# A change to a kernel

A Trainium2 kernel in raw Bass. Each change is traced through the code before it is run; then its result is given, and at the end why.

## The inputs

From the reference program:

~~~python
kernel_name = 'mk_decoder_preln_d1_seqx_r4_df1a2f'
~~~

The reference program's inputs, by name, type and shape:

~~~text
x: float32 [2, 512, 1024]
ctx_4096: float32 [2, 1024, 1024]
L0_attn_Wq: float32 [4096, 1024]
L0_attn_Wk_down: float32 [256, 1024]
L0_attn_Wv_down: float32 [256, 1024]
L0_attn_Wk_up: float32 [1024, 256]
L0_attn_Wv_up: float32 [1024, 256]
L0_attn_Wo: float32 [1024, 4096]
L0_xattn_x1_scale: float32 [1]
L0_xattn_x1_zp: float32 [1]
L0_xattn_x2_scale: float32 [1]
L0_xattn_x2_zp: float32 [1]
L0_ffn_A_w: float32 [512, 1024]
L0_ffn_B_w: float32 [1024, 512]
L0_ffn_Wq_w: float32 [16, 1024]
L0_ffn_keys: float32 [64, 16]
~~~

## The kernel

This version passes the check below. Parts that the changes do not touch are left out, as marked.

~~~python
from contextlib import ExitStack
import concourse.bass as bass
from concourse import mybir
ALU = mybir.AluOpType
ACT = mybir.ActivationFunctionType
F32 = mybir.dt.float32
F16 = mybir.dt.float16
BF16 = mybir.dt.bfloat16
P = 128
BATCH, SEQ, DIM = 2, 512, 1024
TOK = BATCH * SEQ
TT = TOK // P
KT = DIM // P
HEADS, KV_HEADS, HD = 32, 8, 128
GROUP = HEADS // KV_HEADS
LAT = HD // 4
QT = SEQ // P
HALF = 512
CTX_K, CTX_N = 1024, 1024
EXPERTS, RANK, TOP_K, ROUTER = 64, 8, 16, 16
# ... lines 21 to 23 left out
S_H = 2.0 ** 8
# ... lines 25 to 29 left out
S_P = 2.0 ** 8
S_O = 2.0 ** 6
LAT_OUT = S_LAT / (S_H * S_W)
K_OUT = S_K / (S_LAT * S_W)
V_OUT = S_V / (S_LAT * S_W)
Q_OUT = S_Q / (S_H * S_W)
# ... lines 36 to 39 left out
S_AT = {3: 0, 2: 4 * P, 0: 7 * P, 1: 8 * P}
# ... lines 41 to 43 left out
O_AT = {q: (QT - 1 - q) * P for q in range(QT)}
PV_BANK = 5
WO_BANK = (6, 7)
DOWN_BANK = (4, 5, 6, 7)
PAIRS = TT // 2
S_Z = 2.0 ** 4
Z_OUT = S_Z / (S_H * S_W)
ROUTER_OUT = 1.0 / (S_H * S_W)
FFN_OUT = (32 / TOP_K) / (S_Z * S_W)
ROUND = 2.0 ** 23
CENTRE = 128.0
QMAX = 255.0
TAKEN = -3.0e38
CTX_CHUNKS = BATCH * CTX_K // P
TURN_BANK = 0
X_BANK = (1, 2)
H_BANK = (3, 4)
Z_BANK = 5
SMALL_BANK = 6
ZT_BANK = 7
COLUMN_BANK = (3, 4)
SECOND_X_BANK = (Z_BANK, ZT_BANK)
def x_banks(t):
# ... lines 67 to 72 stand in the diff
LEAD = 2
LAG = 2
PAIR_UNITS = 4
DOWN = 4
H_BLOCK = {"B11": 0, "B21": 1, "B22": 2, "T4": 3, "T1": 4, "T2": 5, "T3": 6}
RIGHT = ("B11", "T2", "B21", "T3", "T1", "T4", "B22")
SUMS = ((1, 0, 1), (2, 0, 0), (3, 1, 2), (4, 2, 0), (4, 1, 1), (5, 2, 2), (6, 1, 1))
STEP_SUMS = ((0,), (1, 2), (3, 4, 5), (6,))
UNIT_ORDER = (0, 3, 2, 1)
UNIT_SUM = {0: 1, 3: 3, 2: 5, 1: 6}
STEP_UNITS = ((), (0,), (3, 2), (1,))
STEP_PRODUCTS = ((0, 1), (2, 3), (4, 5), (6,))
BLOCK_SLOT = (0, 1, 2, 3, 0, 1, 2)
A11, A12, A21, A22 = range(4)
Q_BANK = (4, 3)
CYCLES = 2 * KV_HEADS - 1
SUM_TMP = 3
T_ORDER = (("T1", 0, 3), ("T2", 1, 5), ("T4", 2, 7), ("T3", 3, 10))
T_OPS = 10
KV_ORDER = tuple(range(1, KV_HEADS)) + (0,)
KV_USES = (("k", 0), ("v", 0), ("k", 1), ("v", 1))
# ... lines 94 to 122 left out
def decoder_layer(nc, x, ctx_in, wq, wdown, wup, wo, a_w, b_w, router_w, keys, quant, ctx_whole, b_whole, kv_whole, out):
# ... lines 124 to 128 left out
    with ctx:
        ps = ctx.enter_context(nc.psum_tensor("ps", [P, 8, HALF], F32))
        x_sb = sb("x_sb", [P, TT, DIM], F32)
# ... lines 132 to 134 left out
        wq_in = sb("wq_in", [P, 4, HALF], F32)
        wq_sb = sb("wq_sb", [P, 4, 2, HALF], F16)
# ... lines 137 to 150 left out
        stats = sb("stats", [P, 3 * TT, 2, 6], F32)
        mean_var = sb("mean_var", [P, 3 * TT, 2], F32)
        var_eps = sb("var_eps", [P, 3 * TT], F32)
        rstd0 = sb("rstd0", [P, 3 * TT], F32)
        rstd1 = sb("rstd1", [P, 3, 3 * TT], F32)
# ... lines 156 to 158 left out
        b_out = sb("b_out", [P, 2, HALF], F16)
# ... lines 160 to 166 left out
        both_scales = sb("both_scales", [P, 1], F32)
# ... lines 168 to 172 left out
        h3_bias = sb("h3_bias", [P, TT], F32)
# ... lines 174 to 184 left out
        b_parts = (flat(h_b[:, 6:7, :, :, :]).rearrange("p (g n) -> p g n", n=HALF),
                   o_t[:, 0:2, :, :].rearrange("p a b c -> p (a b c)").rearrange("p (g n) -> p g n", n=HALF))
# ... lines 187 to 198 left out
        z_t = q_t[:, 2:4, :, :].rearrange("p a b c -> p a b c")
        h3 = (k_t[:, :, :].rearrange("p a b -> p (a b)").bitcast(F32),
              v_sb[:, :, :, :, :].rearrange("p a b c d -> p (a b c d)").bitcast(F32))
        h3_t = wq_sb[:, :, :, :].rearrange("p a b c -> p (a b c)").rearrange("p (t m n) -> p t m n", t=2, m=2)
# ... lines 203 to 264 left out
        x_folded = sem("x_folded")
        rstd3_done = sem("rstd3_done")
        x_qt_copied = sem("x_qt_copied")
        h3_hi = sem("h3_hi")
# ... lines 269 to 272 left out
        zt_hi = sem("zt_hi")
# ... lines 274 to 277 left out
        x_added = sem("x_added")
        h3_done = sem("h3_done")
        h3_lo = sem("h3_lo")
# ... lines 281 to 283 left out
        zt_lo = sem("zt_lo")
        out_done = sem("out_done")
        x_turned = sem("x_turned")
        column_done = sem("column_done")
        x_done = sem("x_done")
# ... lines 289 to 293 left out
        out_full = sem("out_full")
# ... lines 295 to 311 left out
        def latent_views(b, hp, half, j):
            bank = ps[:, DOWN_BANK[hp], :]
            src = bank[64 * half:64 * half + 64, :].rearrange("p (t i j) -> p i j t", i=4, j=2)[:, :, j, :]
            at = b * SEQ + 64 * (2 * hp + half)
            return src, [lat[64 * j:64 * j + 64, part, :, at:at + 64] for part in range(2)]
# ... lines 317 to 320 left out
        def _(sp):
            sp.dma_start(x_sb[:, 0, :], x[0]).then_inc(x_loaded[0], 16)
            for n in range(DOWN):
                sp.dma_start(x_sb[:, n + 1, :], x[n + 1]).then_inc(x_loaded[n + 1], 16)
                sp.dma_start(down_in[:, n, :], wdown[n]).then_inc(down_loaded[n], 16)
            for t in range(DOWN + 1, TT):
                sp.dma_start(x_sb[:, t, :], x[t]).then_inc(x_loaded[t], 16)
# ... lines 328 to 333 left out
            def load_wq(place, head):
                half = place % 2
                sp.dma_start(wq_in[:, place, :], wq[head][:, half * HALF:(half + 1) * HALF]).then_inc(wq_loaded[place], 16)
# ... lines 337 to 370 left out
            def load_b(g):
                load_side(g, 1, side_in[:, 0:HALF], b_w[g])
# ... lines 373 to 385 left out
            def load_b_part(part):
# ... lines 387 to 391 left out
                sp.dma_start(b_parts[part], b_whole[:, :, part * HALF:(part + 1) * HALF].rearrange("g p n -> p g n"))\
# ... lines 393 to 401 left out
            def turn(g, n):
# ... lines 403 to 412 left out
            def group(g):
                first, last = kind_of(g) == "first", kind_of(g) == "last"
                for u in range(UNITS):
                    if not (first and u == 0):
# ... lines 417 to 421 left out
                        turn(g, u - 1)
# ... lines 423 to 470 left out
            turn(KV_HEADS - 1, UNITS - 1)
# ... lines 472 to 474 left out
            for t in range(TT):
                sp.wait_ge(out_done, 2 * t + 2)
                sp.dma_start(out[t], x_sb[:, t, :]).then_inc(stored, 16)
            sp.wait_ge(stored, 16 * TT)
        @block.gpsimd
        def _(pool):
# ... lines 481 to 494 left out
            def part_sums(n):
# ... lines 496 to 500 left out
                chain = ((0, hi(b12), ALU.subtract, hi(b11)), (0, None, ALU.add, lo(b12)), (0, None, ALU.subtract, lo(b11)),
                         (1, hi(b22), ALU.subtract, q_tmp[:, 0, :]), (1, None, ALU.add, lo(b22)),
                         (2, hi(b21), ALU.subtract, q_tmp[:, 1, :]), (2, None, ALU.add, lo(b21)),
                         (3, hi(b22), ALU.subtract, hi(b12)), (3, None, ALU.add, lo(b22)), (3, None, ALU.subtract, lo(b12)))
                for i, (place, left_, op, right) in enumerate(chain):
# ... lines 506 to 510 left out
                    at = q_tmp[:, place, :]
                    nc.gpsimd.tensor_tensor(at, at if left_ is None else left_, right, op).then_inc(t_op, 1)
# ... lines 513 to 515 left out
            def wq_sum_1(m):
# ... lines 517 to 522 left out
                nc.gpsimd.tensor_tensor(q_tmp[:, SUM_TMP, :], wq_in[:, A21, :], wq_in[:, A22, :], ALU.add)\
# ... lines 524 to 552 left out
            def add_chunk(g, n, b):
                pool.wait_ge(side_read, SIDE * g + 2 * n + 1)
                pool.sem_inc(pool_passed)
                at = ctx_sum[:, b, :]
                nc.gpsimd.tensor_tensor(at, at, side_out[:, n, :], ALU.add).then_inc(ctx_summed, 1)
                pool.wait_ge(ctx_summed, 2 * g + n + 2)
                pool.sem_inc(pool_passed)
            def group(g, b):
                last = kind_of(g) == "last"
                for u in range(UNITS):
# ... lines 563 to 565 left out
                    for q in range(QT):
                        at = prob[:, u % 2, S_AT[q]:S_AT[q] + (q + 1) * P]
                        ins = nc.gpsimd.tensor_scalar(at, at, row_inv[:, u % 2, q:q + 1], S_P, ALU.mult, ALU.mult)
                    ins.then_inc(prob_normed, 1)
                    if u % PAIR_UNITS == 0 and not (last and u >= PAIR_UNITS):
                        wq_sum_4(m)
                    if u % PAIR_UNITS == 2 and not last:
                        wq_sum_1(m + 1)
                    if u % PAIR_UNITS == 3 and not last:
                        wq_sum_2(m + 1)
                    if u == 1:
                        clip(2 * g)
                    if u == 3:
                        add_chunk(g, 0, b)
                    if u == 6:
                        clip(2 * g + 1)
                    if u == 7:
                        add_chunk(g, 1, b)
            with pool.Fori(0, KV_HEADS // 2) as g:
                group(g, 0)
            with pool.Fori(KV_HEADS // 2, KV_HEADS - 1) as g:
# ... lines 587 to 594 stand in the diff
                        nc.gpsimd.tensor_tensor(rstd0[:, k * TT + t:k * TT + t + 1], var_eps[:, k * TT + t:k * TT + t + 1],
                                                minus_half[:, :], ALU.pow).then_inc(pow_done, 1)
        @block.scalar
        def _(act):
            def split_hi(dst, src, signal, scale):
                nc.scalar.activation(dst, src, ACT.Copy, scale=scale).then_inc(signal, 1)
            def block_split(i, place, slot):
                split_hi(wq_sb[:, slot, 0, :], place, wq_hi, S_W)
            def block(i, g, u, step):
                m = 2 * g + u // PAIR_UNITS
                behind = None if i < 2 or not (kind_of(g) == "first" and u < PAIR_UNITS) else True
                if i == 2:
                    act.wait_ge(wq_loaded[A12], 16 * m + 32)
                    if behind:
                        act.wait_ge(gen_done, 2 * DOWN + 28 + PLAIN_Q)
                    else:
                        act.wait_ge(prod_done, 7 * m)
                    place = wq_in[:, A12, :]
                if i == 3:
                    act.wait_ge(wq_summed, 4 * m + 2)
                    if not behind:
# ... lines 616 to 652 left out
            def columns_hi(t):
                for j in range(2):
                    act.wait_ge(ln_turned, 2 * t + j + 1)
                    split_hi(h_block(t // QT, j)[:, 0, :, t % QT * P:(t % QT + 1) * P],
                             ps[:, 2 * (t % 2) + j, :].rearrange("p (k n) -> p k n", k=4), ht_hi, S_H)
            def latent_hi(b, hp):
                act.wait_ge(gen_done, b * DOWN + hp + 1)
                for half in range(2):
                    for j in range(2):
                        src, (hi, _) = latent_views(b, hp, half, j)
                        ins = nc.scalar.activation(hi, src, ACT.Copy, scale=LAT_OUT)
                ins.then_inc(gen_hi, 1)
            def ln1_apply(t):
# ... lines 666 to 668 left out
                nc.scalar.activation(hn[:, t % 2, :], x_sb[:, t, :], ACT.Identity, bias=ln_bias[:, t:t + 1],
                                     scale=rstd1[:, 2, t:t + 1]).then_inc(ln_done, 1)
# ... lines 671 to 744 left out
            def b_split(g):
# ... lines 746 to 748 left out
                split_hi(b_out[:, 0, :], side_in[:, 0:HALF], side_hi, S_W)
# ... lines 750 to 778 left out
            def exponentials(g, n):
                act.wait_ge(scores_read, UNITS * g + n + 1)
                for q in range(QT):
                    at = prob[:, n % 2, S_AT[q]:S_AT[q] + (q + 1) * P]
                    ins = nc.scalar.activation(at, at, ACT.Exp, bias=neg_max[:, n % 2, q:q + 1],
                                               scale=SOFTMAX, accum_out=row_sum[:, n % 2, q:q + 1])
                ins.then_inc(exp_done, 1)
# ... lines 786 to 829 left out
            wo_split(KV_HEADS - 1, 3)
            for n in range(UNITS - LAG, UNITS):
                o_split(KV_HEADS - 1, n)
            def scale_rows(t):
                act.wait_ge(ln2_done, t + 1)
                if t >= 2:
                    act.wait_ge(x_rounded, t - 1)
                nc.scalar.activation(hn[:, t % 2, :], x_sb[:, t, :], ACT.Identity, bias=x_bias[:, t:t + 1],
                                     scale=x_scale[:, 1, t:t + 1]).then_inc(x_affine, 1)
            def sum_rows(t):
                act.wait_ge(x_rounded, t + 1)
                nc.scalar.activation(side_out[:, t % 2, :], x_q[:, t % 2, :], ACT.Identity, scale=shift_scaled[:, 1:2],
                                     accum_out=row_term[:, t:t + 1]).then_inc(row_summed, 1)
            act.wait_ge(ctx_stored, 16 * CTX_CHUNKS)
            act.wait_ge(ctx_summed, CTX_CHUNKS + 1)
            for t in range(STEPS_AHEAD):
                scale_rows(t)
            def copy_turned(t):
                act.wait_ge(x_turned, t + 1)
                nc.scalar.activation(x_qt[:, t % 2, :], ps[:, TURN_BANK, :].bitcast(BF16), ACT.Copy).then_inc(x_qt_copied, 1)
            copy_turned(0)
# ... lines 851 to 856 stand in the diff
                    act.wait_ge(r_done, t + 1)
                    nc.scalar.activation(r_q[:, t % 2, :], ps[0:2 * ROUTER, SMALL_BANK, R_COL:R_COL + P], ACT.Copy,
                                         scale=ROUTER_OUT).then_inc(r_copied, 1)
                if 0 <= i < TT:
                    act.wait_ge(rstd3_done, i + 1)
                    if i >= 2:
                        act.wait_ge(h3_turned, 2 * (i - 1))
                    nc.scalar.activation(h3[i % 2], x_sb[:, i, :], ACT.Identity, bias=h3_bias[:, i:i + 1],
                                         scale=rstd1[:, 2, 2 * TT + i:2 * TT + i + 1]).then_inc(h3_done, 1)
                if 1 <= i and i + 1 < TT:
                    copy_turned(i + 1)
                if 0 <= i - 1 < TT:
                    t = i - 1
                    act.wait_ge(s_done, t + 1)
                    nc.scalar.activation(score[:, t % 2, :], ps[:, SMALL_BANK, S_COL:S_COL + EXPERTS], ACT.Copy)\
                        .then_inc(s_copied, 1)
                    act.wait_ge(best_done, t + 1)
                    nc.scalar.activation(weight[:, t % 2, :], score[:, t % 2, :], ACT.Exp, bias=neg_best[:, t % 2:t % 2 + 1])\
# ... lines 875 to 882 stand in the diff
                        if j == 0 and i >= 2:
                            act.wait_ge(z_done, i - 1)
                        split_hi(h3_t[:, i % 2, 0, j * HALF:(j + 1) * HALF], ps[:, H_BANK[j], :], h3_hi, S_H)
                if 0 <= i - 1 < TT:
                    t = i - 1
                    act.wait_ge(z_turned, t + 1)
                    split_hi(z_t[:, t % 2, 0, :], ps[:, ZT_BANK, :], zt_hi, 1.0)
        @block.vector
        def _(dve):
            newtons = [0]
            def link(ins):
                newtons[0] += 1
                ins.then_inc(newton, 1)
                dve.wait_ge(newton, newtons[0])
            def split_lo(dst, src, hi, signal, scale):
                nc.vector.scalar_tensor_tensor(dst, src, scale, hi, ALU.mult, ALU.subtract).then_inc(signal, 1)
            variances = [0]
            def ln_stats(k, t):
                n = k * TT + t
# ... lines 902 to 907 stand in the diff
                return variances[0]
            def ln_rstd(k, t, turn):
                n = k * TT + t
                dve.wait_ge(pow_done, turn)
                link(nc.vector.tensor_tensor(rstd1[:, 0, n:n + 1], rstd0[:, n:n + 1], rstd0[:, n:n + 1], ALU.mult))
                link(nc.vector.tensor_scalar(rstd1[:, 1, n:n + 1], rstd1[:, 0, n:n + 1], var_eps[:, n:n + 1], -0.5,
                                             ALU.mult, ALU.mult))
                return nc.vector.scalar_tensor_tensor(rstd1[:, 2, n:n + 1], rstd1[:, 1, n:n + 1], 1.5, rstd0[:, n:n + 1],
                                                      ALU.add, ALU.mult)
            def ln1_rstd(t, turn):
                link(ln_rstd(0, t, turn))
                nc.vector.scalar_tensor_tensor(ln_bias[:, t:t + 1], mean_var[:, t, 0:1], -1.0, rstd1[:, 2, t:t + 1],
                                               ALU.mult, ALU.mult).then_inc(rstd_done, 1)
            def ln1_stats(t):
                dve.wait_ge(x_loaded[t], 16)
                return ln_stats(0, t)
            dve.wait_ge(consts, 6)
            nc.vector.tensor_copy(ident_b[:, :], ident[:, :]).then_inc(newton, 1)
            newtons[0] += 1
            def columns_lo(t):
                for j in range(2):
                    dve.wait_ge(ht_hi, 2 * t + j + 1)
                    hi, lo = (h_block(t // QT, j)[:, part, :, t % QT * P:(t % QT + 1) * P] for part in range(2))
                    split_lo(lo, ps[:, 2 * (t % 2) + j, :].rearrange("p (k n) -> p k n", k=4), hi, ht_lo, S_H)
            def latent_lo(b, hp):
                dve.wait_ge(gen_hi, b * DOWN + hp + 1)
                for half in range(2):
                    for j in range(2):
                        src, (hi, lo) = latent_views(b, hp, half, j)
                        ins = nc.vector.scalar_tensor_tensor(lo, src, LAT_OUT, hi, ALU.mult, ALU.subtract)
                ins.then_inc(gen_read, 1)
            def down_lo(n):
                dve.wait_ge(wo_hi, n + 1)
                split_lo(wo_sb[:, n, 1, :], down_in[:, n, :], wo_sb[:, n, 0, :], wo_lo, S_W)
# ... lines 942 to 957 left out
            def block_split(place, slot, number):
                dve.wait_ge(wq_hi, number)
                split_lo(wq_sb[:, slot, 1, :], place, wq_sb[:, slot, 0, :], wq_lo, S_W)
            def up_split(n):
                dve.wait_ge(up_hi, n + 1)
                split_lo(up[:, n % 2, 1, :], up_in[:, n % 3, :], up[:, n % 2, 0, :], up_lo, S_W)
# ... lines 964 to 969 left out
            split_lo(router_sb[:, :, 1, :], router_in[:, :].rearrange("p (k r) -> p k r", r=ROUTER), router_sb[:, :, 0, :],
                     router_lo, S_W)
            dve.wait_ge(quant_loaded, 16)
            link(nc.vector.reciprocal(inv_scale[:, 0:1], quant_sb[:, 0:1]))
            link(nc.vector.reciprocal(inv_scale[:, 1:2], quant_sb[:, 2:3]))
            link(nc.vector.tensor_tensor(both_scales[:, :], quant_sb[:, 0:1], quant_sb[:, 2:3], ALU.mult))
            for n in range(2):
                link(nc.vector.tensor_scalar(shift[:, n:n + 1], quant_sb[:, 2 * n + 1:2 * n + 2], -1.0, CENTRE,
                                             ALU.mult, ALU.add))
            for n in range(2):
                link(nc.vector.tensor_scalar(shift_scaled[:, n:n + 1], shift[:, n:n + 1], both_scales[:, :], None, ALU.mult))
            link(nc.vector.tensor_scalar(shift_scaled[:, 2:3], shift_scaled[:, 0:1], shift[:, 1:2], float(CTX_K),
                                         ALU.mult, ALU.mult))
            for hp in range(DOWN):
                latent_lo(1, hp)
            def kv_lo(n):
                for i, (kind, b) in enumerate(KV_USES):
# ... lines 987 to 989 left out
                    split_lo(place[:, 1, b * SEQ:(b + 1) * SEQ], ps[:, kv_bank(v), :], place[:, 0, b * SEQ:(b + 1) * SEQ],
                             gen_read, K_OUT if kind == "k" else V_OUT)
            def t_split(n):
                k, (name, place, _) = n // 4, T_ORDER[n % 4]
                dve.wait_ge(t_hi, n + 1)
                split_lo(h_b[:, H_BLOCK[name], 1, k, :], q_tmp[:, place, :], h_b[:, H_BLOCK[name], 0, k, :], t_lo, 1.0)
# ... lines 996 to 1005 left out
            def plain_q(i):
                dve.wait_ge(q_hi, i + 1)
                split_lo(q_t[:, i, 1, :], ps[:, 4 + i, :], q_t[:, i, 0, :], q_lo, Q_OUT)
# ... lines 1009 to 1022 left out
            def combine(g, u, n):
# ... lines 1024 to 1035 left out
                nc.vector.scalar_tensor_tensor(q_tmp[:, dst, :], ps[:, Q_BANK[product % 2], :], Q_OUT, q_tmp[:, src, :],
                                               ALU.mult, ALU.add).then_inc(combined, 1)
            def q_part(g, u, unit):
# ... lines 1039 to 1042 left out
                split_lo(q_t[:, slot, 1, :], q_tmp[:, SUMS[UNIT_SUM[unit]][2], :], q_t[:, slot, 0, :], q_lo, 1.0)
# ... lines 1044 to 1046 left out
            def wo_split(g, n):
                dve.wait_ge(wo_hi, DOWN + 4 * g + n + 1)
                split_lo(wo_sb[:, n % 4, 1, :], wo_in[:, n % 2, :], wo_sb[:, n % 4, 0, :], wo_lo, S_W)
            def wo_add(number, bank, c):
                dve.wait_ge(wo_done, number)
                t, half = c // 2, c % 2
                at = x_sb[:, t, half * HALF:(half + 1) * HALF]
                nc.vector.scalar_tensor_tensor(at, ps[:, bank, :], WO_OUT, at, ALU.mult, ALU.add).then_inc(wo_read, 1)
# ... lines 1055 to 1058 left out
            def maxima(g, u):
                if not (isinstance(g, int) and g == 0 and u < 2):
                    dve.wait_ge(p_lo, UNITS * g + u - 1)
                for i, tiles in enumerate(S_BANKS):
                    dve.wait_ge(scores_done, 3 * (UNITS * g + u) + i + 1)
                    dve.sem_inc(dve_passed)
                    for q in tiles:
                        width = (q + 1) * P
                        at = S_AT[q]
                        ins = nc.vector.tensor_tensor_reduce(
                            prob[:, u % 2, at:at + width],
                            ps[:, at // HALF, at % HALF:at % HALF + width], mask[:, SEQ - width:SEQ],
                            1.0, MASKED, ALU.add, ALU.max, row_max[:, u % 2, q:q + 1])
                ins.then_inc(max_done, 1)
                dve.wait_ge(max_done, UNITS * g + u + 1)
                nc.vector.tensor_scalar(neg_max[:, u % 2, :], row_max[:, u % 2, :], -SOFTMAX, None,
                                        ALU.mult).then_inc(scores_read, 1)
            def p_split(g, n):
                dve.wait_ge(p_hi, UNITS * g + n + 1)
                split_lo(prob_s[:, 1, :], prob[:, n % 2, :], prob_s[:, 0, :], p_lo, 1.0)
            def o_split(g, n):
                b, head = n % 2, n % UNITS // 2
                dve.wait_ge(o_hi, UNITS * g + n + 1)
                split_lo(o_t[:, head, 1, b * SEQ:(b + 1) * SEQ], ps[:, PV_BANK, :],
# ... lines 1083 to 1130 left out
            def column_add(b):
                for j in range(2):
                    dve.wait_ge(column_done, 2 * b + j + 1)
                    nc.vector.tensor_scalar(column_term[:, b, j * HALF:(j + 1) * HALF], ps[:, COLUMN_BANK[j], :],
                                            shift_scaled[:, 0:1], shift_scaled[:, 2:3], ALU.mult, ALU.add)\
                        .then_inc(column_read, 1)
            def last_outputs():
# ... lines 1138 to 1151 left out
                for c in range(WO_CHUNKS):
                    number = LAST_WO + 2 * WO_STEP + c + 1
                    wo_add(number, PAIR1_BANK[c % 8], c)
                    for t in range(STEPS_AHEAD):
                        if c == 2 * t + 1:
                            dve.wait_ge(wo_read, number)
                            turns[t] = quantise_start(t)
                        if c == 4 + 3 * t:
                            quantise_apply(t, turns[t])
                        if c == 6 + 3 * t:
                            quantise_end(t)
            def a_split(n):
                dve.wait_ge(wq_hi, 7 * (CYCLES - 1) + 11 + n + 1)
                split_lo(a_sb[:, 1, n, :], wq_in[:, 2 * (n % 2):2 * (n % 2) + 2, :].rearrange("p a b -> p (a b)"),
                         a_sb[:, 0, n, :], wq_lo, S_W)
            def b_split(g):
                dve.wait_ge(side_hi, g + 1)
                split_lo(b_out[:, 1, :], side_in[:, 0:HALF], b_out[:, 0, :], side_read, S_W)
            def ctx_round(g, n):
# ... lines 1171 to 1174 left out
                nc.vector.tensor_scalar(side_out[:, n, :], side_in[:, :], ROUND, -(ROUND + CENTRE),
                                        ALU.add, ALU.add).then_inc(side_read, 1)
            def quantise_start(t):
                turn = ln_stats(1, t)
                return turn
            def quantise_apply(t, turn):
                n = TT + t
                link(ln_rstd(1, t, turn))
                link(nc.vector.scalar_tensor_tensor(x_scale[:, 0, t:t + 1], rstd1[:, 2, n:n + 1], -1.0, inv_scale[:, 0:1],
                                                    ALU.mult, ALU.mult))
                nc.vector.tensor_tensor(x_scale[:, 1, t:t + 1], rstd1[:, 2, n:n + 1], inv_scale[:, 0:1], ALU.mult)
                nc.vector.scalar_tensor_tensor(x_bias[:, t:t + 1], mean_var[:, n, 0:1], x_scale[:, 0, t:t + 1],
                                               quant_sb[:, 1:2], ALU.mult, ALU.add).then_inc(ln2_done, 1)
            def quantise_end(t):
                at = hn[:, t % 2, :]
                dve.wait_ge(x_affine, t + 1)
                link(nc.vector.tensor_scalar(at, at, QMAX, 0.0, ALU.min, ALU.max))
                if t >= 2:
                    dve.wait_ge(x_turned, t - 1)
                    dve.wait_ge(row_summed, t - 1)
                nc.vector.tensor_scalar(x_q[:, t % 2, :], at, ROUND, -(ROUND + CENTRE), ALU.add, ALU.add)\
                    .then_inc(x_rounded, 1)
            group(0)
            with dve.Fori(1, KV_HEADS - 1) as g:
                group(g)
            group(KV_HEADS - 1)
            last_outputs()
            def fold(t):
                b = t // QT
                dve.wait_ge(x_affine, t + 1)
                dve.wait_ge(row_summed, t + 1)
                dve.wait_ge(column_read, 4)
                nc.vector.scalar_tensor_tensor(x_sb[:, t, :], column_term[:, b, :], row_term[:, t:t + 1], x_sb[:, t, :],
                                               ALU.add, ALU.add).then_inc(x_folded, 1)
            def out_add(t, j):
                at = slice(j * HALF, (j + 1) * HALF)
# ... lines 1211 to 1239 stand in the diff
                    link(nc.vector.max(best[:, t % 2, 0, :], score[:, t % 2, :]))
                    nc.vector.tensor_scalar(neg_best[:, t % 2:t % 2 + 1], best[:, t % 2, 0, 0:1], -1.0, None, ALU.mult)\
                        .then_inc(best_done, 1)
                    link(nc.vector.match_replace(left[:, t % 2, 0, :], best[:, t % 2, 0, :], score[:, t % 2, :], TAKEN))
                    link(nc.vector.max(best[:, t % 2, 1, :], left[:, t % 2, 0, :]))
                    link(nc.vector.match_replace(left[:, t % 2, 1, :], best[:, t % 2, 1, :], left[:, t % 2, 0, :], TAKEN))
                    dve.wait_ge(weighted, t + 1)
                    link(nc.vector.scalar_tensor_tensor(gate[:, t % 2, :], left[:, t % 2, 1, :], TAKEN, weight[:, t % 2, :],
                                                        ALU.is_equal, ALU.mult, accum_out=gate_sum[:, t:t + 1]))
                    dve.wait_ge(z_done, t + 1)
                    if t >= 1:
                        dve.wait_ge(z_turned, t)
                    nc.vector.scalar_tensor_tensor(
                        gated.rearrange("p (e r) -> p e r", r=RANK),
                        ps[:, Z_BANK, :].rearrange("p (e r) -> p e r", r=RANK), Z_OUT,
                        gate[:, t % 2, :].unsqueeze(2).to_broadcast([P, EXPERTS, RANK]), ALU.mult, ALU.mult)\
# ... lines 1256 to 1278 stand in the diff
            def split_product(out_, pairs, start=True, stop=True):
                n = 0
                for lhs, rhs in pairs:
                    for i, j in PASSES:
                        ins = nc.tensor.matmul(out_, lhs(i), rhs(j), start=start and n == 0,
                                               stop=stop and n == 3 * len(pairs) - 1)
                        n += 1
                return ins
            pe.wait_ge(consts, 6)
            def columns(t):
                pe.wait_ge(ln_done, t + 1)
                for j in range(2):
                    if t >= 2:
                        pe.wait_ge(ht_lo, 2 * (t - 2) + j + 1)
                    for k in range(4):
                        at = (4 * j + k) * P
                        ins = nc.tensor.transpose(ps[:, 2 * (t % 2) + j, k * P:(k + 1) * P],
                                                  hn[:, t % 2, at:at + P], ident[:, :])
                    ins.then_inc(ln_turned, 1)
            for t in range(2):
                columns(t)
            for pair in range(PAIRS):
                b, part = pair // 2, pair % 2
                at = part * 2 * P
                for hp in range(DOWN):
# ... lines 1304 to 1311 left out
                    ins = split_product(ps[:, DOWN_BANK[hp], part * 2 * P:(part + 1) * 2 * P],
                                        [(lambda i, k=k: wo_sb[:, hp, i, k * P:(k + 1) * P],
                                          lambda j, k=k: h_block(b, k // 4)[:, j, k % 4, at:at + 2 * P])
                                         for k in range(KT)])
                    if part == 1:
                        ins.then_inc(gen_done, 1)
            def up_part(n, i, which, c):
                at = (2 * which + c) * HD
                return up[:, n % 2, i, at:at + HD]
# ... lines 1321 to 1324 left out
            def v_product(n, b, bank):
                for s in range(QT):
                    at = b * SEQ + s * P
                    ins = split_product(ps[:, bank, s * P:(s + 1) * P],
                                        [(lambda i, c=c: lat[:, i, 2 + c, at:at + P],
                                          lambda j, c=c: up_part(n, j, 1, c)) for c in range(2)])
                return ins
# ... lines 1332 to 1366 left out
            def wo_product(bank, pair, c):
                t, half = c // 2, c % 2
                at = t // QT * SEQ + O_AT[t % QT]
                split_product(ps[:, bank, :],
                              [(lambda i, n=n: o_t[:, n, i, at:at + P],
                                lambda j, n=n: wo_sb[:, n, j, half * HALF:(half + 1) * HALF])
# ... lines 1373 to 1388 left out
            def outputs(g, n):
# ... lines 1390 to 1399 left out
                for k in range(QT):
                    tiles = QT - max(k, 1)
                    ins = split_product(ps[:, PV_BANK, 0:tiles * P],
# ... lines 1403 to 1405 left out
                ins.then_inc(pv_done, 1)
            def scores(g, u):
# ... lines 1408 to 1419 left out
                for tiles in S_BANKS:
                    for q in tiles:
                        at, width = S_AT[q], (q + 1) * P
                        ins = split_product(ps[:, at // HALF, at % HALF:at % HALF + width],
                                            [(lambda i: q_t[:, q_slot(half, unit), i, q * P:(q + 1) * P],
                                              lambda j: k_t[:, j, b * SEQ:b * SEQ + width])])
                    ins.then_inc(scores_done, 1)
# ... lines 1427 to 1454 left out
                    pe.wait_ge(wo_read, LAST_WO + c + 3)
                elif c < 8:
                    pe.wait_ge(column_read, 4)
                else:
                    pe.wait_ge(wo_read, LAST_WO + 2 * WO_STEP + c - 8 + 1)
                wo_inputs(KV_HEADS - 1, 1, c)
                wo_product(PAIR1_BANK[c % 8], 1, c)
            def column_sums(b):
                pe.wait_ge(ctx_summed, KT * (b + 1) + 1)
                if b == 0:
                    pe.wait_ge(combined, 7 * CYCLES)
                    pe.wait_ge(wq_lo, 7 * (CYCLES - 1) + 11 + KT // 2)
                else:
                    pe.wait_ge(column_read, 2)
                for j in range(2):
                    nc.tensor.matmul(ps[:, COLUMN_BANK[j], :], ones[:, :], ctx_sum[:, b, j * HALF:(j + 1) * HALF],
                                     start=True, stop=True).then_inc(column_done, 1)
            def turn_x(t):
                pe.wait_ge(x_rounded, t + 1)
                if t == 0:
                    pe.wait_ge(wo_read, last_reader(TURN_BANK))
# ... lines 1476 to 1482 stand in the diff
                ins.then_inc(x_turned, 1)
            def x_product(t):
                b = t // QT
                pe.wait_ge(x_qt_copied, t + 1)
                if t < 2:
                    pe.wait_ge(wo_read, max(last_reader(bank) for bank in x_banks(t)))
                if t % QT == 0:
                    pe.wait_ge(ctx_loaded[b], 16)
                for j in range(2):
# ... lines 1492 to 1502 stand in the diff
            outputs(KV_HEADS - 1, UNITS - 2)
            for i in range(WO_STEP, 2 * WO_STEP):
                pair0_chunk(i)
                if i == WO_STEP:
                    column_sums(1)
            outputs(KV_HEADS - 1, UNITS - 1)
            for c in range(WO_CHUNKS):
                pair1_chunk(c)
                if c == WO_CHUNKS - 4:
                    turn_x(0)
            turn_x(1)
            x_product(0)
            x_product(1)
            def out_product(t, j):
                split_product(ps[:, X_BANK[j], :],
                              [(lambda n, k=k: z_t[:, t % 2, n, k * P:(k + 1) * P],
                                lambda m, k=k: b_parts[m][:, 2 * k + j, :]) for k in range(BT)]
                              ).then_inc(out_full, 1)
            def turn_z(t):
                pe.wait_ge(z_gated, t + 1)
                if t >= 1:
                    pe.wait_ge(zt_lo, t)
                for k in range(BT):
                    ins = nc.tensor.transpose(ps[:, ZT_BANK, k * P:(k + 1) * P], gated[:, k * P:(k + 1) * P], ident[:, :])
                ins.then_inc(z_turned, 1)
            for i in range(TT + STEPS_AHEAD):
                if 2 <= i < TT:
                    x_product(i)
                if 0 <= i - 1 < TT:
                    t = i - 1
                    pe.wait_ge(h3_lo, 2 * t + 2)
                    if t == 0:
                        pe.wait_ge(router_lo, 1)
                        pe.wait_ge(wq_lo, 7 * (CYCLES - 1) + 11 + KT // 2)
                    if t >= 1:
                        pe.wait_ge(s_copied, t)
                    for n in range(2 * KT):
                        k, part = n // 2, n % 2
                        ins = nc.tensor.matmul(ps[0:2 * ROUTER, SMALL_BANK, R_COL:R_COL + P],
                                               router_sb[:, k, :, :].rearrange("p a r -> p (a r)"),
                                               h3_t[:, t % 2, part, k * P:(k + 1) * P],
# ... lines 1544 to 1550 stand in the diff
                                  [(lambda n, k=k: h3_t[:, t % 2, n, k * P:(k + 1) * P],
                                    lambda m, k=k: a_sb[:, m, k // 2, (k % 2) * HALF:(k % 2 + 1) * HALF]) for k in range(KT)]
                                  ).then_inc(z_done, 1)
                if 2 <= i + 1 < TT:
                    turn_x(i + 1)
                if 0 <= i - 1 < TT:
                    t = i - 1
                    pe.wait_ge(r_copied, t + 1)
                    nc.tensor.matmul(ps[:, SMALL_BANK, S_COL:S_COL + EXPERTS], r_q[:, t % 2, :], keys_sb[:, :],
                                     start=True, stop=True).then_inc(s_done, 1)
                if 0 <= i - 2 < TT:
                    t = i - 2
                    pe.wait_ge(zt_lo, t + 1)
# ... lines 1564 to 1570 stand in the diff
                    for j in range(2):
                        if i >= 1:
                            pe.wait_ge(h3_lo, 2 * (i - 1) + j + 1)
                        for k in range(4):
                            at = j * HALF + k * P
                            ins = nc.tensor.transpose(ps[:, H_BANK[j], k * P:(k + 1) * P], h3[i % 2][:, at:at + P],
                                                      ident[:, :])
                        ins.then_inc(h3_turned, 1)
                if i == TT:
                    turn_z(TT - 1)
                if 0 <= i - 2 < TT:
                    out_product(i - 2, 1)
                if 0 <= i - 1 < TT - 1:
                    turn_z(i - 1)
def layouts(np, x, ctx_4096, Wq, Wk_down, Wv_down, Wk_up, Wv_up, Wo, A_w, B_w, Wq_w, keys):
    c = np.ascontiguousarray
    down = np.stack([Wk_down.reshape(KV_HEADS, LAT, DIM), Wv_down.reshape(KV_HEADS, LAT, DIM)], 1)
    down = down.reshape(DOWN, P, KT, P).transpose(0, 3, 2, 1)
    ups = [w.reshape(KV_HEADS, HD, 2, P).transpose(0, 3, 2, 1) for w in (Wk_up, Wv_up)]
    return {
        "x": c(x.reshape(TT, P, DIM)),
        "ctx": c(ctx_4096.reshape(CTX_CHUNKS, P, CTX_N)),
# ... lines 1593 to 1597 left out
        "b_w": c(B_w.T.reshape(BT, P, 2, HALF).transpose(0, 2, 1, 3).reshape(B_PIECES, P, HALF)),
# ... lines 1599 to 1601 left out
def kernel(**inputs):
# ... lines 1603 to 1614 left out
    b_whole = nc.dram_tensor("b_parts", (B_PIECES, P, 2 * HALF), F16, kind="Internal").ap()
# ... lines 1616 to 1621 left out
~~~

## The check

Each version is built for the chip and then run in the instruction-level simulator with its race detector on. The run must end, and the outputs must be finite and agree with the reference within bounds. A version can fail by a data race, a semaphore race, a deadlock, NaN or inf, wrong values, a read of memory that it has not written, or a refusal by the build. The simulator fills memory that was never written with NaN and refuses most reads of bytes that still belong to an earlier tile.

## Change 1, to the kernel above

~~~diff
--- before.py
+++ after.py
@@ -67,6 +67,7 @@
     return SECOND_X_BANK if t == 1 else X_BANK
 R_COL, S_COL = 0, P
 STEPS_AHEAD = 2
+ROUND_AHEAD = 3
 UNITS = GROUP * BATCH
 WO_CHUNKS = 2 * TT
 WO_STEP = 4
@@ -587,8 +588,8 @@
                 group(g, 1)
             group(KV_HEADS - 1, 1)
             n = TT
-            for i in range(-STEPS_AHEAD, TT):
-                for t, k in ((i, 2), (i + STEPS_AHEAD, 1)):
+            for i in range(-ROUND_AHEAD, TT):
+                for t, k in ((i, 2), (i + ROUND_AHEAD, 1)):
                     if 0 <= t < TT:
                         n += 1
                         pool.wait_ge(var_done, n)
@@ -851,6 +852,7 @@
             sum_rows(0)
             copy_turned(1)
             sum_rows(1)
+            scale_rows(2)
             for i in range(0, TT + STEPS_AHEAD):
                 if 0 <= i - 1 < TT:
                     t = i - 1
@@ -875,8 +877,8 @@
                         .then_inc(weighted, 1)
                 if 1 <= i and i + 1 < TT:
                     sum_rows(i + 1)
-                if 0 <= i < TT - STEPS_AHEAD:
-                    scale_rows(i + STEPS_AHEAD)
+                if i + ROUND_AHEAD < TT:
+                    scale_rows(i + ROUND_AHEAD)
                 if 0 <= i < TT:
                     for j in range(2):
                         act.wait_ge(h3_turned, 2 * i + j + 1)
@@ -902,6 +904,8 @@
                 for j in range(2):
                     ins = nc.vector.bn_stats(stats[:, n, j, :], x_sb[:, t, j * HALF:(j + 1) * HALF])
                 link(ins)
+                return ln_variance(n)
+            def ln_variance(n):
                 link(nc.vector.bn_aggr(mean_var[:, n, :], stats[:, n, :, :].rearrange("p a b -> p (a b)")))
                 nc.vector.tensor_scalar(var_eps[:, n:n + 1], mean_var[:, n, 1:2], EPS, None, ALU.add).then_inc(var_done, 1)
                 variances[0] += 1
@@ -1211,29 +1215,46 @@
                 dve.wait_ge(out_full, 2 * t + j + 1)
                 nc.vector.scalar_tensor_tensor(x_sb[:, t, at], ps[:, X_BANK[j], :], gate_scale[:, t:t + 1],
                                                x_sb[:, t, at], ALU.mult, ALU.add).then_inc(out_done, 1)
+            def x_add(t):
+                dve.wait_ge(x_folded, t + 1)
+                n = 2 * TT + t
+                for j in range(2):
+                    at = slice(j * HALF, (j + 1) * HALF)
+                    dve.wait_ge(x_done, 2 * t + j + 1)
+                    nc.vector.scalar_tensor_tensor(x_sb[:, t, at], ps[:, x_banks(t)[j], :], both_scales[:, :],
+                                                   x_sb[:, t, at], ALU.mult, ALU.add).then_inc(x_added, 1)
+                    dve.wait_ge(x_added, 2 * t + j + 1)
+                    ins = nc.vector.bn_stats(stats[:, n, j, :], x_sb[:, t, at])
+                link(ins)
+                return ln_variance(n)
+            def bias3(t, turn):
+                n = 2 * TT + t
+                link(ln_rstd(2, t, turn))
+                nc.vector.scalar_tensor_tensor(h3_bias[:, t:t + 1], mean_var[:, n, 0:1], -1.0, rstd1[:, 2, n:n + 1],
+                                               ALU.mult, ALU.mult).then_inc(rstd3_done, 1)
+            def h3_split(t):
+                for j in range(2):
+                    at = slice(j * HALF, (j + 1) * HALF)
+                    dve.wait_ge(h3_hi, 2 * t + j + 1)
+                    split_lo(h3_t[:, t % 2, 1, at], ps[:, H_BANK[j], :], h3_t[:, t % 2, 0, at], h3_lo, S_H)
+            def z_split(t):
+                dve.wait_ge(zt_hi, t + 1)
+                split_lo(z_t[:, t % 2, 1, :], ps[:, ZT_BANK, :], z_t[:, t % 2, 0, :], zt_lo, 1.0)
+            fold(0)
+            fold(1)
+            quantise_apply(2, quantise_start(2))
+            quantise_end(2)
             for i in range(TT + STEPS_AHEAD):
+                if i < TT:
+                    turn3 = x_add(i)
                 if i == 0:
-                    fold(0)
-                if i < TT:
-                    t = i
-                    dve.wait_ge(x_done, t + 1)
-                    dve.wait_ge(x_folded, t + 1)
-                    for j in range(2):
-                        at = slice(j * HALF, (j + 1) * HALF)
-                        ins = nc.vector.scalar_tensor_tensor(x_sb[:, t, at], ps[:, x_banks(t)[j], :], both_scales[:, :],
-                                                             x_sb[:, t, at], ALU.mult, ALU.add)
-                    ins.then_inc(x_added, 1)
-                    dve.wait_ge(x_added, t + 1)
-                    turn3 = ln_stats(2, t)
-                if i + STEPS_AHEAD < TT:
-                    turn2 = quantise_start(i + STEPS_AHEAD)
-                if i < TT:
-                    n = 2 * TT + i
-                    link(ln_rstd(2, i, turn3))
-                    nc.vector.scalar_tensor_tensor(h3_bias[:, i:i + 1], mean_var[:, n, 0:1], -1.0, rstd1[:, 2, n:n + 1],
-                                                   ALU.mult, ALU.mult).then_inc(rstd3_done, 1)
-                if i + STEPS_AHEAD < TT:
-                    quantise_apply(i + STEPS_AHEAD, turn2)
+                    bias3(i, turn3)
+                if i + ROUND_AHEAD < TT:
+                    turn2 = quantise_start(i + ROUND_AHEAD)
+                if 0 < i < TT:
+                    bias3(i, turn3)
+                if i + ROUND_AHEAD < TT:
+                    quantise_apply(i + ROUND_AHEAD, turn2)
                 if 0 <= i - 1 < TT:
                     t = i - 1
                     dve.wait_ge(s_copied, t + 1)
@@ -1256,23 +1277,22 @@
                         .then_inc(z_gated, 1)
                     link(nc.vector.reciprocal(gate_inv[:, t:t + 1], gate_sum[:, t:t + 1]))
                     link(nc.vector.tensor_scalar(gate_scale[:, t:t + 1], gate_inv[:, t:t + 1], FFN_OUT, None, ALU.mult))
-                if i + STEPS_AHEAD < TT:
-                    quantise_end(i + STEPS_AHEAD)
-                if i + 1 < TT:
-                    fold(i + 1)
                 if 0 <= i - 2 < TT:
                     out_add(i - 2, 0)
-                if i < TT:
-                    for j in range(2):
-                        at = slice(j * HALF, (j + 1) * HALF)
-                        dve.wait_ge(h3_hi, 2 * i + j + 1)
-                        split_lo(h3_t[:, i % 2, 1, at], ps[:, H_BANK[j], :], h3_t[:, i % 2, 0, at], h3_lo, S_H)
+                if i == 0:
+                    h3_split(i)
+                if i + ROUND_AHEAD < TT:
+                    quantise_end(i + ROUND_AHEAD)
+                if 0 < i < TT:
+                    h3_split(i)
+                if i == TT:
+                    z_split(i - 1)
                 if 0 <= i - 2 < TT:
                     out_add(i - 2, 1)
-                if 0 <= i - 1 < TT:
-                    t = i - 1
-                    dve.wait_ge(zt_hi, t + 1)
-                    split_lo(z_t[:, t % 2, 1, :], ps[:, ZT_BANK, :], z_t[:, t % 2, 0, :], zt_lo, 1.0)
+                if 0 <= i - 1 < TT - 1:
+                    z_split(i - 1)
+                if 1 <= i and i + 1 < TT:
+                    fold(i + 1)
         @block.tensor
         def _(pe):
             PASSES = ((0, 0), (0, 1), (1, 0))
@@ -1476,7 +1496,7 @@
                 if t >= 1:
                     pe.wait_ge(x_qt_copied, t)
                 if t >= 2:
-                    pe.wait_ge(x_done, t - 1)
+                    pe.wait_ge(x_done, 2 * (t - 1))
                 for k in range(KT):
                     ins = nc.tensor.transpose(ps[:, TURN_BANK, :].bitcast(BF16)[:, k * P:(k + 1) * P],
                                               x_q[:, t % 2, k * P:(k + 1) * P], ident_b[:, :])
@@ -1492,11 +1512,11 @@
                     if t >= 3:
                         pe.wait_ge(out_done, 2 * (t - 3) + j + 1)
                     if t == 2:
-                        pe.wait_ge(x_added, 1)
+                        pe.wait_ge(x_added, j + 1)
                     for k in range(KT):
                         ins = nc.tensor.matmul(ps[:, x_banks(t)[j], :], x_qt[:, t % 2, k * P:(k + 1) * P],
                                                ctx_q[:, b, k, j * HALF:(j + 1) * HALF], start=k == 0, stop=k == KT - 1)
-                ins.then_inc(x_done, 1)
+                    ins.then_inc(x_done, 1)
             for i in range(WO_STEP):
                 pair0_chunk(i)
             column_sums(0)
@@ -1544,7 +1564,7 @@
                                                start=n == 0, stop=n == 2 * KT - 1)
                     ins.then_inc(r_done, 1)
                     if t == 0:
-                        pe.wait_ge(x_added, 2)
+                        pe.wait_ge(x_added, 4)
                     if t >= 1:
                         pe.wait_ge(z_gated, t)
                     split_product(ps[:, Z_BANK, :],
@@ -1564,7 +1584,7 @@
                     if t == 0:
                         for part in range(2):
                             pe.wait_ge(b_loaded[part], 16)
-                    pe.wait_ge(x_added, min(i + 1, TT))
+                    pe.wait_ge(x_added, 2 * min(i + 1, TT))
                     out_product(t, 0)
                 if 0 <= i < TT:
                     pe.wait_ge(h3_done, i + 1)
~~~

### Trace

1. The hunks, in order.
   - `ROUND_AHEAD = 3` is new.
   - Pool: the loop runs from -3 and pairs (i, k=2) with (i+3, k=1), over `var_done`/`pow_done`.
   - ACT: a `scale_rows(2)` is added before the loop, and the loop calls `scale_rows(i + 3)`. This touches `hn` and `x_affine`.
   - DVE: `ln_variance` is split out of `ln_stats`.
   - DVE main loop: `x_add`, `bias3`, `h3_split` and `z_split` are named. Folds 0 and 1 and rounding 2 move ahead of the loop. `x_added` counts per half. The tail is reordered, with `z_split(TT-1)` now before `out_add(TT-2, 1)`.
   - PE: `x_done` counts per half. The waits in `turn_x`, `x_product`, the z product and `out_product` are rescaled.

2. Does Pool's order match DVE's variances? Pool takes k=1 for t=0,1,2 (n=9,10,11), then (0,k2),(3,k1),(1,k2),(4,k1), up to (4,k2),(7,k1), then (5..7,k2). DVE does `quantise_start` 0 and 1 in `last_outputs` and 2 before the loop. After that come `x_add(0)`, start 3, `x_add(1)`, start 4, and from i=5 only `x_add`. The two sequences match, and `return variances[0]` supplies the matching turn.

3. Is `x_sb[:, 2, :]` final when `quantise_start(2)` reads it? Chunks 4 and 5 were added in `last_outputs`. `quantise_apply(1)` at c=7 and `quantise_end(1)` at c=9 contain `link` waits on later DVE instructions. VectorE is strict FIFO by the Trainium skill's tensor engine page, so those chunks are done. Chunks 8 and 9, for start 4 at i=1, precede the link of `quantise_end(1)`. Chunks 10 to 15 precede the links made before the loop. Closed.

4. The prologue, tried as a deadlock.
   - `fold(1)` needs `row_summed` 2. ACT runs `sum_rows(0)`, `copy_turned(1)`, `sum_rows(1)`.
   - `copy_turned(1)` needs `x_turned` 2. PE's `turn_x(1)` needs `x_rounded` 2 and `x_qt_copied` 1, and both are available.
   - `scale_rows(2)` then waits `ln2_done` 3, which `quantise_apply(2)` gives, and `x_rounded` 1, which frees `hn[:, 0]`.
   - `quantise_end(2)` waits `x_affine` 3, `x_turned` 1 and `row_summed` 1, so both readers of `x_q` slot 0 are done. No cycle.

5. Halved `x_done`. `x_product(t)` posts 2t+1 and 2t+2. `turn_x(t)` waits `2 * (t - 1)`, which means product t-2 is whole, so `x_qt[:, t % 2]` is free for the copy. `x_add` reads bank `x_banks(t)[0]` while PE writes the other bank: 1 against 2, or 5 against 7. These are different banks, so there is no collision. `x_product(2)` waits `x_added` j+1, the reader of the same bank in `x_add(0)`. The z product waits `x_added` 4, which covers `x_add(1)` on banks 5 and 7. Closed.

6. Trip i=1.
   - DVE: `x_add(1)` needs `x_folded` 2 and `x_done` 4, both ready. Then come start 4, `bias3(1)`, apply 4 and the top-k of t=0.
   - PE: R(0), z(0), `turn_x(2)` (`x_rounded` 3, `x_done` 2), the keys product, then transposes on `h3_done` 2.
   - ACT: the copies, `sum_rows(2)`, then `scale_rows(4)` on `ln2_done` 5.
   - `quantise_end(4)` needs `x_affine` 5, `x_turned` 3 and `row_summed` 3. All are posted without needing `h3_lo` of this trip. `fold(2)` then needs `row_summed` 3. No cycle.

7. Trip i=2 and the last trips for rounding. `out_product(0, 0)` waits `x_added` 6, from the top of DVE trip 2. `x_folded` 3 came at the end of trip 1. `out_add(0,0)` waits `out_full` 1, and PE reaches that after keys(1), which needs only `r_copied` 2. `quantise_end(5)` needs `x_turned` 4 and `row_summed` 4, both from this trip's earlier work. `scale_rows` ends with t=7 at i=4, and `turn_x(7)` at i=6 finds `x_rounded` 8. Closed.

8. Reuse of `X_BANK` by the out products. `out_product` holds no wait of its own, so is `out_add(t-1, j)` ordered before `out_product(t, j)`?
   - For i=3..7, PE waits `x_added` 2(i+1). The matching `x_add(i)` follows `out_add(i-3, 1)` on DVE, so it is ordered.
   - For i=8, `min(i + 1, TT)` holds the wait at 16, posted at the top of DVE trip 7, before `out_add(5, ·)`. The remaining wait is `pe.wait_ge(zt_lo, 7)`. `z_split(6)` comes in trip 7 under `if 0 <= i - 1 < TT - 1`, after `out_add(5, 1)`. Ordered.

9. For i=9, PE waits `zt_lo` 8 and `x_added` 16, runs `out_product(7, 0)`, then `out_product(7, 1)` with no further wait.
   - `zt_lo` 8 comes from `z_split(7)`. In DVE trip 8 the new order is `out_add(6, 0)`, then `if i == TT: z_split(i - 1)`, then `out_add(6, 1)`.
   - For j=0 the bank 1 reader `out_add(6, 0)` precedes the increment, so it is ordered.
   - For j=1, `out_add(6, 1)` reads `ps[:, X_BANK[1], :]`, bank 2, after the increment to 8. PE's `out_product(7, 1)` writes the same bank 2.

10. Does another wait cover that pair? `out_done` is awaited on PE only in `x_product`, whose last trip is i=7. `h3_lo`, `z_gated` and `r_copied` waits stop at trip 8, and `turn_z(7)` waits `z_gated` 8, all posted before `out_add(6, 1)`. `out_full` 14 orders only `out_product(6, 1)` before that read. The removed text had both `out_add(i-2, ·)` ahead of the z split, so there `zt_lo` 8 covered bank 2, and that cover is gone. The time taken by `out_product(7, 0)` is no ordering. The PSUM page of the Trainium skill says a TensorE write against a VectorE read in one bank and quadrant is a collision, and that it must be guarded by semaphore.

11. Does the tail hang? At i=8, `z_split(7)` needs `zt_hi` 8. ACT needs `z_turned` 8 from `turn_z(7)`, which precedes `out_product(6, 1)`. `z_gated` 8 was posted in the same DVE trip, earlier. The run proceeds to the unordered pair.

12. Weighing: counts, prologue and slot reuse close. One fault stands on every schedule as a missing order: bank 2 is read by `out_add(6, 1)` and written by `out_product(7, 1)` with nothing between. Values would probably be right by timing, so the race detector is the likely first failure.

Verdict before the run: it fails with a data race (chance of passing: 8 in 100).

### Result

The version failed with a data race.

~~~text
PsumBankConflict: PSUM bank conflict (core 0): DVE READ(ps) and the earlier PE WRITE(ps) both use PSUM bank 2, partitions 0-31, and nothing orders them: the earlier instruction is PE instruction #6355 and engine DVE is only synchronized with PE instructions through #6336.
Prior Instruction I-8675 :  PE Matmult out=[dt.float32@ps_set+1024:[[4096, 128], [1, 512]]] in=[dt.float16@h_b_set+27136:[[28672, 128], [1, 512]], dt.float16@q_t_set+3328:[[4096, 128], [1, 128]]] start_tensor_calc=False stop_tensor_calc=False tile_size=(128, 128) tile_position=(0, 0) 
Current Instruction I-4493 : DVE TensorScalarPtr wait:S[out_full]>=14 out=[dt.float32@x_sb_set+6656:[[8192, 128], [1, 512]]] in=[dt.float32@ps_set+1024:[[4096, 128], [1, 512]], dt.float32@gate_scale_set+6:[[8, 128], [1, 1]], dt.float32@x_sb_set+6656:[[8192, 128], [1, 512]]] op0=AluOpType.mult reverse0=False op1=AluOpType.add reverse1=False apply_transpose=False is_tensor_scalar_addr=False is_scalar_tensor_tensor=True is_tensor_tensor_scan=False negate_second_output=False  update:S[out_done]++1
~~~

## Trying a fix

Steps 9 and 10 found this fault. DVE I-4493, with `out_full` >= 14 and `gate_scale` +6, is `out_add(6, 1)`; PE #6355, at `ps` +1024, belongs to `out_product(7, 1)`. A repair can make that product wait for `out_done` 14, keeping the early `z_split`.

~~~diff
--- before.py
+++ after.py
@@ -1600,4 +1600,6 @@
                     turn_z(TT - 1)
                 if 0 <= i - 2 < TT:
+                    if i == TT + 1:
+                        pe.wait_ge(out_done, 2 * (i - 2))
                     out_product(i - 2, 1)
                 if 0 <= i - 1 < TT - 1:
~~~

At i=9 the wait is for 14, which `out_add(6, 1)` itself posts, so its read of bank 2 is over before the write. That read needs `out_full` 14 from trip 8, posted before the wait, so no cycle arises. Later `out_done` increments come from the same in-order engine. Earlier products keep their cover through `x_added` or `zt_lo`. The remaining risk is a second fault in left-out lines that this conflict hid. Chance of passing: 91 in 100.

The patched version passed the check.

The pass bears out the missing edge and shows that no second fault lay behind it for this check; the patched version was not run on a chip. The wait cures the fault and orders only the product that lacked an order. The new loop order stays whole, and what is given up is the unguarded overlap alone. By the printed waits, the earlier trips need no mending.

## Why change 1 failed

The PSUM page of the Trainium skill gives the rule: a TensorE write and a VectorE read of one bank and quadrant need a semaphore between them. A signal covers only its own instruction and what is ordered before that. Before the change, `zt_lo` 8 came after both halves of `out_add(6, ·)`.

On a chip such an overlap is a hardware error, with wrong data likely. Whether the two would overlap there is unsettled (not run): `out_product(7, 0)` runs in between, giving slack but no order.

The trace in hindsight. The forecast in the trace was right, by the real cause. Steps 9 and 10 decided it, and they hold. The guess in step 12 that values would probably be right by timing finds no support in the message, which names the write of `out_product(7, 1)` as the earlier of the two accesses.

To carry over. When a change moves a signalling instruction ahead of another on the same engine, list every later access, in PSUM or SBUF, that relied on that signal to cover the instruction moved past, and recount the final loop trips, where other covering waits have stopped or are clamped by a `min`.
